# A change to a kernel

A Trainium2 kernel in Tile. Each change is traced through the code before it is run; then its result is given, and at the end why.

## The inputs

From the reference program:

~~~python
kernel_name = 'mk_decoder_postln_d1_seqx_r4_25ef60'
~~~

The reference program's inputs, by name, type and shape:

~~~text
x: float32 [32, 256, 256]
ctx_1024: float32 [32, 256, 256]
L0_attn_W_in: float32 [1024, 256]
L0_attn_b_in: float32 [1024]
L0_attn_conv_w: float32 [512, 1, 3]
L0_attn_conv_b: float32 [512]
L0_attn_W_x: float32 [96, 512]
L0_attn_W_dt: float32 [512, 64]
L0_attn_b_dt: float32 [512]
L0_attn_A_log: float32 [512, 16]
L0_attn_W_out: float32 [256, 512]
L0_attn_b_out: float32 [256]
L0_xattn_w_q: float32 [256, 256]
L0_xattn_b_q: float32 [256]
L0_xattn_w_k: float32 [256, 256]
L0_xattn_b_k: float32 [256]
L0_xattn_w_v: float32 [256, 256]
L0_xattn_b_v: float32 [256]
L0_xattn_w_o: float32 [256, 256]
L0_xattn_b_o: float32 [256]
L0_ffn_w1: float32 [8, 256, 704]
L0_ffn_w3: float32 [8, 256, 704]
L0_ffn_w2: float32 [8, 704, 256]
~~~

## The kernel

This version passes the check below. Parts that the changes do not touch are left out, as marked.

~~~python
from contextlib import ExitStack
import concourse.bass as bass
import concourse.tile as tile
from concourse import mybir
from concourse.masks import make_identity
from concourse._compat import with_exitstack
F32 = mybir.dt.float32
AF = mybir.ActivationFunctionType
ALU = mybir.AluOpType
AX = mybir.AxisListType
PSUM = bass.MemoryType.PSUM
DRAM = bass.MemoryType.DRAM
P = 128
B, L, D = 32, 256, 256
DI, NS, DTR = 512, 16, 64
NDC = DI // P
CHUNK = 64
NL = 8
DL = 16
NQ = NS // NL
GB = 2
STRIP = DL * GB
NBLK = DI // STRIP
NJ = P // STRIP
STEPS = B * NBLK
AHEAD = 3
HBUFS = 6
RING = 6
H, DK = 16, 16
NG = 4
XP = DTR + 1 + 2 * NS
E, FF = 8, 704
NFC = 6
CT = L // E
LANDING = 4.5
PATIENCE = 15.0
MARGIN = 0.5
EPS = 1e-5
class Clock:
    def __init__(self):
        self.at = {"PE": 0.0, "ACT": 0.0, "DVE": 0.0, "POOL": 0.0, "SP": 0.0}
        self.base = 0.0
        self.now = 0.0
    def spend(self, engine, us, after=0.0):
        self.at[engine] = max(self.at[engine], after, self.base) + us
        return self.at[engine] + 0.3
class Chain:
    def __init__(self, gen, lag):
        self.gen, self.lag, self.over = gen, lag, False
        self.ready, self.engine = 0.0, "SP"
    def time(self):
        t = self.ready() if callable(self.ready) else self.ready
        return t if t is None or self.engine != "DVE" else t + MARGIN
    def step(self, clock, base):
        clock.base = base
        try:
            self.ready, self.engine = next(self.gen)
        except StopIteration:
            self.over = True
def in_order(clock, chains):
    while True:
        live = [(c, c.time()) for c in chains if not c.over]
# ... lines 63 to 69 left out
        start, _, _, c = min(rivals, key=lambda x: x[1:3])
        clock.now = max(clock.now, start)
        c.step(clock, start)
@with_exitstack
def decoder_kernel(ctx: ExitStack, tc: tile.TileContext, a: dict, out: bass.AP):
    nc = tc.nc
    clock = Clock()
    spend = clock.spend
    cpool = ctx.enter_context(tc.tile_pool(name="const", bufs=1))
    dram = ctx.enter_context(tc.tile_pool(name="dram", bufs=1, space=DRAM))
    ident = cpool.tile([P, P], F32, name="ident")
    make_identity(nc, ident)
    power = cpool.tile([P, 2, 1], F32, name="power")
    nc.gpsimd.memset(power, -0.5)
    x2d = dram.tile([B, L, D], F32, name="x2d")
    ph = ctx
    ph.enter_context(tc.manual_schedule())
    wp = ph.enter_context(tc.tile_pool(name="w", bufs=1))
    keep = ph.enter_context(tc.tile_pool(name="keep", bufs=1))
    unit1 = ph.enter_context(tc.tile_pool(name="unit1", bufs=1))
    unit2 = ph.enter_context(tc.tile_pool(name="unit2", bufs=2))
    unit3 = ph.enter_context(tc.tile_pool(name="unit3", bufs=3))
    esp = ph.enter_context(tc.tile_pool(name="esp", bufs=4))
    ldp = ph.enter_context(tc.tile_pool(name="ldp", bufs=AHEAD + 1))
    hp = ph.enter_context(tc.tile_pool(name="hp", bufs=HBUFS))
    small = ph.enter_context(tc.tile_pool(name="small", bufs=4))
    bcd = ph.enter_context(tc.tile_pool(name="bcd", bufs=2, space=DRAM))
    ps_bu = ph.enter_context(tc.tile_pool(name="ps_bu", bufs=1, space=PSUM))
    ps_mm = ph.enter_context(tc.tile_pool(name="ps_mm", bufs=RING, space=PSUM))
    xs, x1s, cts = {}, {}, {}
    def load_x(b):
        xs[b] = unit2.tile([P, 2, D], F32, tag="x", name=f"x_{b}")
        nc.sync.dma_start(xs[b], a["x"][b].rearrange("(t p) d -> p t d", p=P))
        xs_at[b] = clock.now + LANDING
    def load_x1(b):
        x1s[b] = unit2.tile([P, 2, D], F32, tag="x1", name=f"x1_{b}")
        nc.sync.dma_start(x1s[b], a["x"][b].rearrange("(t p) d -> p t d", p=P))
    def load_ctx(b):
        cts[b] = unit1.tile([P, 2, L], F32, tag="ctxT", name=f"ctxT_{b}")
        nc.sync.dma_start(cts[b], a["ctxT"][b].rearrange("(k p) t -> p k t", p=P))
    def weight(name, rows, cols):
        t = wp.tile([P, rows // P, cols], F32, name=name)
        nc.sync.dma_start(t, a[name].rearrange("(k p) c -> p k c", p=P))
        return t
    def column(name, cols):
        t = wp.tile([P, cols], F32, name=name)
        nc.sync.dma_start(t, a[name])
        return t
    def row(name):
        t = wp.tile([P, D], F32, name=name)
        nc.sync.dma_start(t, a[name].partition_broadcast(P))
        return t
    w_in = weight("w_in", D, 2 * DI)
    b_in = column("b_in", 2 * NDC)
    conv_w = column("conv_w", NDC * 3)
    conv_b = column("conv_b", NDC)
    w_x = wp.tile([P, NDC, XP], F32, name="w_x")
    nc.gpsimd.memset(w_x[:, :, DTR : DTR + 1], 0.0)
    src = a["w_x"].rearrange("(k p) c -> p k c", p=P)
    nc.sync.dma_start(w_x[:, :, :DTR], src[:, :, :DTR])
    nc.sync.dma_start(w_x[:, :, DTR + 1 :], src[:, :, DTR:])
    w_dt = wp.tile([DTR + 1, DI], F32, name="w_dt")
    nc.sync.dma_start(w_dt[:DTR], a["w_dt"])
    for c in range(NDC):
        src = a["b_dt"][:, c : c + 1].rearrange("p o -> o p")
        nc.sync.dma_start(w_dt[DTR:, c * P : (c + 1) * P], src)
    one = wp.tile([P, 1], F32, name="one")
    nc.gpsimd.memset(one, 0.0)
    nc.gpsimd.memset(one[DTR : DTR + 1], 1.0)
    a_neg = wp.tile([P, NJ, GB, NDC * NQ], F32, name="a_neg")
    src = a["a_log"].rearrange("(j r g) (k n) -> j g k r n", r=DL, g=GB, n=NL)
    for k in range(NDC * NQ):
        for j in range(NJ):
            for g in range(GB):
                nc.sync.dma_start(a_neg[:, j, g, k : k + 1], src[j, g, k].unsqueeze(2))
    nc.scalar.preload_act_table_set("natural_log_exp_and_others")
    nc.scalar.activation(a_neg, a_neg, AF.Exp)
    nc.vector.tensor_scalar_mul(a_neg, a_neg, -1.0)
    b_out = row("b_out")
    w_k = weight("w_k", D, NG * P)
    b_k = column("b_k", NG)
    w_v = weight("w_v", D, D)
    w_out = weight("w_out", DI, D)
    w_q = weight("w_q", D, NG * P)
    b_q = column("b_q", NG)
    w_o = weight("w_o", D, D)
    b_o = row("b_o")
    b_v = wp.tile([P, 2, 1], F32, name="b_v")
    nc.sync.dma_start(b_v, a["b_v"].rearrange("(k p o) -> p k o", p=P, o=1))
    xpad = keep.tile([P, NDC, L + 2], F32, name="xpad")
    for i in range(2):
        nc.vector.tensor_scalar_mul(xpad[:, :, i], b_in[:, :NDC], -1.0)
    for k in range(3):
        t = small.tile([P, NDC], F32, tag="ln_st", name="tap_b")
        tap = conv_w.rearrange("p (c k) -> p c k", k=3)[:, :, k]
        nc.vector.tensor_tensor(t, b_in[:, :NDC], tap, ALU.mult)
        nc.vector.tensor_tensor(conv_b, conv_b, t, ALU.add)
    taps = keep.tile([P, NDC * 3, P], F32, name="taps")
# ... lines 168 to 170 left out
    for i in range(3):
        t = keep.tile([P, GB, NQ, L], F32, name=f"da_{i}")
        nc.gpsimd.memset(t, 0.0)
        das.append(t)
    sel_y = keep.tile([P, GB, STRIP], F32, name="sel_y")
    nc.gpsimd.memset(sel_y, 0.0)
    for g in range(GB):
        at = sel_y[:, g].rearrange("p (r g) -> p g r", g=GB)[:, g]
# ... lines 179 to 189 left out
    sel_b = keep.tile([XP - NS, NQ, P], F32, name="sel_b")
    nc.gpsimd.memset(sel_b, 0.0)
    nc.gpsimd.affine_select(
# ... lines 193 to 196 left out
        base=-DTR - 1,
        pattern=[[-NL, NQ], [0, DL], [-1, NL]],
        channel_multiplier=1,
    )
    v = keep.tile([P, 2, H, 32], F32, name="v")
    nc.gpsimd.memset(v, 0.0)
    nc.gpsimd.memset(v[:, :, :, DK : DK + 1], 1.0)
    mpad = keep.tile([P, 2, NG, P], F32, name="mpad")
    nc.gpsimd.memset(mpad, 0.0)
    asking = []
    free = [0.0] * RING
    def take(n, rank, t):
        asking.append(rank)
        def when():
            if len(free) < n or min(asking) < rank:
                return None
            return max(t, sorted(free)[n - 1])
        yield when, "PE"
        asking.remove(rank)
        free.sort()
        del free[:n]
    def done(n, t):
        free.extend(n * [t])
    def bank(name):
        return ps_mm.tile([P, 2 * L], F32, tag="mm", name=name)
    bv = unit1.tile([P, 2, P], F32, tag="xT", name="bv")
    nc.vector.tensor_copy(bv, b_v.to_broadcast([P, 2, P]))
    ps = bank("ps_bv")
    for k in range(2):
        nc.tensor.matmul(ps[:, :D], bv[:, k, :], w_o[:, k, :], start=(k == 0), stop=(k == 1))
    nc.vector.tensor_tensor(b_o, ps[:, :D], b_o, ALU.add)
    MM = 0.43
    EV = {1: 0.47, 2: 0.6, 4: 1.06}
    VE = {1: 0.41, 2: 0.69}
    GP = {1: 0.7, 2: 1.27, 4: 2.36}
    def layernorm(tiles, t):
        n = len(tiles)
        mv = small.tile([P, n, 2], F32, tag="ln_mv", name="ln_mv")
        for i, x in enumerate(tiles):
            st = small.tile([P, 6], F32, tag="ln_st", name="ln_st")
            nc.vector.bn_stats(st, x)
            nc.vector.bn_aggr(mv[:, i, :], st)
        yield spend("DVE", 0.6 * n, t), "POOL"
        rstd = small.tile([P, n, 1], F32, tag="ln_rstd", name="ln_rstd")
        nc.gpsimd.tensor_scalar_add(rstd, mv[:, :, 1:2], EPS)
        nc.gpsimd.tensor_tensor(rstd, rstd, power[:, :n, :], ALU.pow)
        off = small.tile([P, n, 1], F32, tag="ln_off", name="ln_off")
# ... lines 244 to 250 left out
        return spend("ACT", 0.6 * n)
    def transposes(src):
        ps = bank("ps_tr").rearrange("p (k t n) -> p k t n", k=2, t=2)
        for k in range(2):
            for t in range(2):
                nc.tensor.transpose(ps[:, k, t, :], src[:, t, k * P : (k + 1) * P], ident)
        return ps.rearrange("p k t n -> p k (t n)"), spend("PE", 0.6)
    def product(name, lefts, rights):
        ps = bank(name).rearrange("p (j n) -> p j n", j=2)
        for j in range(2):
            terms = list(zip(lefts(j), rights(j)))
            for k, (l, r) in enumerate(terms):
                nc.tensor.matmul(ps[:, j, :], l, r, start=(k == 0), stop=(k == len(terms) - 1))
        return ps, spend("PE", 2 * len(terms) * MM)
    def biased(dst, f, bias, ps, c2, first=0):
        for c in (2 * c2, 2 * c2 + 1):
            nc.scalar.activation(
                dst[:, c], ps[:, c % 2], f, bias=bias[:, first + c : first + c + 1]
            )
        return spend("ACT", 2 * EV[1])
    xs_at, xps, dds, sress, bcds, ygs, spread, silus = {}, {}, {}, {}, {}, {}, {}, []
    gated, stored = {}, []
    def exps():
        nc.scalar.preload_act_table_set("natural_log_exp_and_others")
        spend("ACT", 1.28)
    def pre(b):
        yield from take(1, 3, xs_at[b])
        ps, t = transposes(xs.pop(b))
        yield t, "ACT"
        xT = unit1.tile([P, 2, L], F32, tag="xT", name=f"xT_{b}")
        nc.scalar.copy(xT, ps)
        t = tx = spend("ACT", EV[2])
        done(1, t)
        def project(m2):
            return product(
                "ps_in",
                lambda j: [w_in[:, k, (2 * m2 + j) * P : (2 * m2 + j + 1) * P] for k in range(2)],
                lambda j: [xT[:, k, :] for k in range(2)],
            )
# ... lines 290 to 298 left out
        for m2, (ps, t) in enumerate(pss):
# ... lines 300 to 305 left out
        sres = unit3.tile([P, NDC, L], F32, tag="sres", name=f"sres_{b}")
        for m2 in range(2):
# ... lines 308 to 311 left out
            done(1, tg)
        yield from take(2, 3, t)
        pss = []
        for c2 in range(2):
            ps, t = product(
                "ps_conv",
                lambda j: [taps[:, 3 * (2 * c2 + j) + k, :] for k in range(3)],
                lambda j: [xpad[:, 2 * c2 + j, k : k + L] for k in range(3)],
            )
            pss.append(ps)
            yield t - 0.3, "PE" if c2 == 0 else "ACT"
        spend("ACT", 1.28)
        u = unit1.tile([P, NDC, L], F32, tag="u", name=f"u_{b}")
        for c2 in range(2):
            t = biased(u, AF.Silu, conv_b, pss[c2], c2)
            done(1, t)
        nc.scalar.activation(sres, sres, AF.Silu)
        spend("ACT", EV[4])
        sress[b] = sres
        while silus:
            silus.pop(0)()
        exps()
        yield from take(1, 3, t)
        ps = bank("ps_x")[:, :L]
        for k in range(NDC):
            nc.tensor.matmul(
                ps[:XP], w_x[:, k, :], u[:, k, :], start=(k == 0), stop=(k == NDC - 1)
            )
        yield spend("PE", NDC * MM), "ACT"
        xp = unit2.tile([P, L], F32, tag="xp", name=f"xp_{b}")
        nc.scalar.activation(xp[:XP], ps[:XP], AF.Identity, bias=one[:XP])
        t = spend("ACT", EV[1])
        done(1, t)
        xps[b] = xp
        bcds[b] = bcd.tile([NS, L], F32, tag="bcd", name=f"bcd_{b}")
# ... lines 347 to 359 left out
        z = unit1.tile([P, NDC, L], F32, tag="delta", name=f"delta_{b}")
        e = unit1.tile([P, NDC, L], F32, tag="e", name=f"ez_{b}")
        for c2, (ps, t) in enumerate(pss):
            cc = slice(2 * c2, 2 * c2 + 2)
            nc.scalar.activation(e[:, cc], ps, AF.Abs)
            nc.scalar.activation(z[:, cc], ps, AF.Relu)
            t = spend("ACT", 2 * EV[2], t)
            done(1, t)
        nc.scalar.activation(e, e, AF.Exp, scale=-1.0)
        yield spend("ACT", EV[4]), "POOL"
        for h in range(2):
            cc = slice(2 * h, 2 * h + 2)
            lost = unit1.tile([P, 2, L], F32, tag="xT", name=f"lost_{b}")
            nc.gpsimd.tensor_scalar(lost, e[:, cc], 1.0, -1.0, op0=ALU.add, op1=ALU.add)
            nc.gpsimd.tensor_tensor(lost, e[:, cc], lost, ALU.subtract)
            nc.gpsimd.tensor_tensor(z[:, cc], z[:, cc], lost, ALU.add)
            yield spend("POOL", 3 * GP[2]), "POOL" if h == 0 else "ACT"
        nc.scalar.activation(e, e, AF.Ln, bias=1.0)
        yield spend("ACT", EV[4]), "POOL"
        nc.gpsimd.tensor_tensor(z, z, e, ALU.add)
        yield spend("POOL", GP[4]), "POOL"
        while b >= 2 and b - 2 not in gated:
            yield lambda: gated.get(b - 2), "SP"
        dds[b] = bcd.tile([2, DI, L], F32, tag="dd", name=f"dd_{b}")
        nc.sync.dma_start(dds[b][0].rearrange("(c p) t -> p c t", p=P), z)
        load_c(b)
        nc.gpsimd.tensor_tensor(u, z, u, ALU.mult)
        t = spend("POOL", GP[4])
        yield t, "SP"
        nc.sync.dma_start(dds[b][1].rearrange("(c p) t -> p c t", p=P), u)
        spread[b] = t + 3.0
    def pres():
        for b in range(B):
            yield from pre(b)
        while silus:
            silus.pop(0)()
    loads, lds_at, c_bcs, b_bcs, das_of, bus, hs = {}, {}, {}, {}, {}, {}, {}
    decayed, recurred, summable = {}, {}, {}
    h_free = [0.0] * HBUFS
    def load_step(i):
        b, k = divmod(i, NBLK)
        t = ldp.tile([P, 2, GB, L], F32, tag="ld", name=f"ld_{b}_{k}")
        for s in range(2):
            src = dds[b][s, k * STRIP : (k + 1) * STRIP].rearrange("(r g) t -> r (g t)", g=GB)
            nc.sync.dma_start(
                t[:, s].rearrange("p g t -> p (g t)"),
                src.unsqueeze(1).to_broadcast([DL, NL, GB * L]),
            )
        loads[i] = t
        lds_at[i] = clock.now + LANDING
    def load_c(b):
        t = unit2.tile([P, NQ, L], F32, tag="c_bc", name=f"c_bc_{b}")
        for q in range(NQ):
            src = bcds[b][q * NL : (q + 1) * NL]
            nc.sync.dma_start(t[:, q], src.unsqueeze(0).to_broadcast([DL, NL, L]))
        c_bcs[b] = t
    def spread_b(b):
        t = ps_bu.tile([P, NQ, L], F32, tag="b_bc", name=f"b_bc_{b}")
        xp = xps.pop(b)
        for q in range(NQ):
            nc.tensor.matmul(t[:, q, :], sel_b[:, q, :], xp[: XP - NS], start=True, stop=True)
        b_bcs[b] = t, spend("PE", NQ * MM)
# ... lines 422 to 440 left out
    def scan():
        for i in range(AHEAD):
            yield lambda: spread.get(0), "SP"
            load_step(i)
        spread_b(0)
        for i in range(STEPS):
            b, k = divmod(i, NBLK)
            if i + AHEAD < STEPS:
                yield lambda: spread.get((i + AHEAD) // NBLK), "SP"
                load_step(i + AHEAD)
            yield max(lds_at[i], b_bcs[b][1], recurred.get(i - 1, 0.0) - 0.3 - MARGIN), "DVE"
            b_bc = b_bcs[b][0]
            for g in range(GB):
                if g:
                    yield t - 0.3 - MARGIN, "DVE"
                bu = ps_bu.tile([P, NQ, L], F32, tag="bu", name="bu")
                nc.vector.tensor_tensor(
                    bu, loads[i][:, 1, g].unsqueeze(1).to_broadcast([P, NQ, L]), b_bc, ALU.mult
                )
                t = spend("DVE", 0.66)
                if g == GB - 1:
                    del loads[i]
                    if k == NBLK - 1 and b + 1 < B:
                        yield t, "PE"
                        spread_b(b + 1)
                t -= 0.3 + MARGIN
                if g == 0:
                    yield lambda: (
                        max(t, decayed[i], min(h_free)) if i in decayed and h_free else None
                    ), "DVE"
                    h_free.sort()
                    del h_free[0]
                    h = hs[i] = hp.tile([P, GB, NQ, L], F32, tag="h", name="h")
                else:
                    yield t, "DVE"
                nc.vector.tensor_tensor_scan(
                    h[:, g].rearrange("p q t -> p (q t)"),
                    das_of[i][:, g].rearrange("p q t -> p (q t)"),
                    bu.rearrange("p q t -> p (q t)"),
                    0.0,
                    op0=ALU.mult,
                    op1=ALU.add,
                )
                t = spend("DVE", 1.17)
            del das_of[i]
            recurred[i] = t
    def weighted():
        for i in range(STEPS):
            yield lambda: recurred.get(i), "POOL"
            c_bc = c_bcs[i // NBLK].unsqueeze(1).to_broadcast([P, GB, NQ, L])
            nc.gpsimd.tensor_tensor(hs[i], hs[i], c_bc, ALU.mult)
            summable[i] = spend("POOL", GP[4])
    def sums():
        for i in range(NJ - 1, STEPS, NJ):
            b, c = i // NBLK, i % NBLK // NJ
            yield lambda: None if c == 0 and len(ygs) == 2 else summable.get(i), "PE"
            yield from take(1, 1, summable[i])
            y = bank("y")[:, :L]
            for g in range(GB):
                for q in range(NQ):
                    for j in range(NJ):
                        nc.tensor.matmul(
                            y[32 * j : 32 * j + 32, :],
                            sel_y[:, g, :],
                            hs[i - NJ + 1 + j][:, g, q, :],
                            start=(g == 0 and q == 0),
                            stop=(g == GB - 1 and q == NQ - 1),
                            tile_position=(0, 32 * j),
                            skip_group_check=True,
                        )
            t = spend("PE", GB * NQ * MM + 0.3)
            h_free.extend(NJ * [t])
            for j in range(NJ):
                del hs[i - j]
            yield t, "DVE"
            if c == 0:
                ygs[b] = unit2.tile([P, NDC, L], F32, tag="yg", name=f"yg_{b}")
            nc.vector.tensor_tensor(ygs[b][:, c, :], y, sress[b][:, c, :], ALU.mult)
            t = spend("DVE", VE[1])
            done(1, t)
            if c == NDC - 1:
                gated[b] = t
    kts, x1Ts, attended, oSs, ending = {}, {}, [], [], []
    def keys():
        for b in range(B):
            load_ctx(b)
            t0 = clock.now + LANDING
            yield lambda: max(t0, attended[-1] if b else 0.0) if len(attended) >= b else None, "PE"
            ctxT = cts.pop(b)
            kT = unit1.tile([P, NG, L], F32, tag="kT", name=f"kT_{b}")
            for g2 in range(2):
                yield from take(1, 4, t0)
                ps, t = product(
                    "ps_qk",
                    lambda j: [
                        w_k[:, k, (2 * g2 + j) * P : (2 * g2 + j + 1) * P] for k in range(2)
                    ],
                    lambda j: [ctxT[:, k, :] for k in range(2)],
                )
                yield t, "ACT"
                t = biased(kT, AF.Identity, b_k, ps, g2)
                done(1, t)
            yield from take(1, 4, t0)
            ps, t = product(
                "ps_v",
                lambda t: [ctxT[:, k, t * P : (t + 1) * P] for k in range(2)],
                lambda t: [w_v[:, k, :] for k in range(2)],
            )
            yield t, "ACT"
            nc.scalar.copy(v[:, :, :, :DK], ps.rearrange("p t (h d) -> p t h d", d=DK))
            t = spend("ACT", EV[2])
            done(1, t)
            kts[b] = kT, t
    def mixes():
        for b in range(B):
            if b >= 2:
                yield lambda: stored[b - 2] + 3.0 if len(stored) >= b - 1 else None, "SP"
            load_x1(b)
            yield clock.now + LANDING, "POOL"
            x1 = x1s[b]
            nc.gpsimd.tensor_tensor(
                x1, x1, b_out.unsqueeze(1).to_broadcast([P, 2, D]), ALU.add
            )
            spend("POOL", GP[2])
            yield lambda: gated.get(b), "PE"
            yield from take(1, 2, gated[b])
            yg = ygs.pop(b)
            ps, t = product(
                "ps_out",
                lambda t: [yg[:, k, t * P : (t + 1) * P] for k in range(NDC)],
                lambda t: [w_out[:, k, :] for k in range(NDC)],
            )
            yield t, "DVE"
            nc.vector.tensor_tensor(x1, ps, x1, ALU.add)
            t = spend("DVE", VE[2])
            done(1, t)
            t = yield from layernorm([x1[:, t, :] for t in range(2)], t)
            yield lambda: None if x1Ts else t, "PE"
            yield from take(1, 2, t)
            ps, t = transposes(x1)
            yield t, "ACT"
            x1T = unit1.tile([P, 2, L], F32, tag="x1T", name=f"x1T_{b}")
            nc.scalar.copy(x1T, ps)
            t = spend("ACT", EV[2])
            done(1, t)
            x1Ts[b] = x1T, t
            yield t, "POOL"
            nc.gpsimd.tensor_tensor(x1, x1, b_o.unsqueeze(1).to_broadcast([P, 2, D]), ALU.add)
            spend("POOL", GP[2])
    def attn(b):
        yield lambda: x1Ts[b][1] if b in x1Ts else None, "PE"
        x1, (x1T, tx) = x1s.pop(b), x1Ts[b]
        qT = unit1.tile([P, NG, L], F32, tag="qT", name=f"qT_{b}")
        for g2 in range(2):
            yield from take(1, 2, tx)
            ps, t = product(
                "ps_qk",
                lambda j: [w_q[:, k, (2 * g2 + j) * P : (2 * g2 + j + 1) * P] for k in range(2)],
                lambda j: [x1T[:, k, :] for k in range(2)],
            )
            yield t, "ACT"
            tq = biased(qT, AF.Identity, b_q, ps, g2)
            done(1, tq)
        del x1Ts[b]
        yield lambda: max(tq, kts[b][1]) if b in kts else None, "PE"
        kT = kts.pop(b)[0]
        def scores(g, left, right):
            ss = [bank("s").rearrange("p (t n) -> p t n", t=2) for _ in range(4)]
            for t in range(2):
                for j in range(4):
                    r = 32 * j
                    nc.tensor.matmul(
                        ss[j][:, t, :],
                        left[r : r + 32, g, t * P : (t + 1) * P],
                        right[r : r + 32, g, :],
                        start=True,
                        stop=True,
                    )
            return ss, spend("PE", 2 * MM + 0.5)
        t = tq
        for g in range(NG):
            yield from take(4, 2, tq)
            ss, ts = scores(g, qT, kT)
            for j, s in enumerate(ss):
                yield ts, "DVE"
                nc.vector.tensor_reduce(mpad[:, :, g, 32 * j + DK], s, AX.X, ALU.max)
                t = spend("DVE", VE[2])
                done(1, t)
        for g2 in range(2):
            yield from take(1, 2, t)
            ps = bank("ps_m").rearrange("p (j t n) -> p j t n", j=2, t=2)
            for j in range(2):
                for n in range(2):
                    nc.tensor.transpose(ps[:, j, n, :], mpad[:, n, 2 * g2 + j, :], ident)
            yield spend("PE", 0.6), "DVE"
            q2 = qT[:, 2 * g2 : 2 * g2 + 2, :]
            nc.vector.tensor_tensor(q2, q2, ps.rearrange("p j t n -> p j (t n)"), ALU.subtract)
            tq = spend("DVE", VE[2])
            done(1, tq)
        def attend(g, ess):
            oT = bank("ps_oT")[:, :L]
            for k in range(2):
                for j in range(4):
                    nc.tensor.matmul(
                        oT[32 * j : 32 * j + 32, :],
                        v[:, k, 4 * g + j, :],
                        ess[j][:, k, :],
                        start=(k == 0),
                        stop=(k == 1),
                        tile_position=(0, 32 * j),
                        skip_group_check=True,
                    )
            return oT, spend("PE", 2 * MM + 0.3)
        last, oS, te = None, None, 0.0
        for g in range(NG + 1):
            if g < NG:
                yield from take(4, 2, tq)
                ss, ts = scores(g, kT, qT)
            if g:
                yield from take(1, 0, te)
                oT, to = attend(g - 1, last)
            if g < NG:
                ess = []
                for s in ss:
                    yield ts, "ACT"
                    es = esp.tile([P, 2, L], F32, tag="es", name="es")
                    nc.scalar.activation(es, s, AF.Exp, scale=1.0 / DK**0.5)
                    ess.append(es)
                    te = spend("ACT", EV[2])
                    done(1, te)
                last = ess
            else:
                attended.append(to)
            if g:
                if g % 2:
                    yield lambda: None if oSs else to, "ACT"
                    oS = unit1.tile([P, 2, L], F32, tag="oT", name="oS")
                else:
                    yield to, "ACT"
                nc.scalar.copy(oS[:, (g - 1) % 2, :], oT)
                t = spend("ACT", EV[1])
                done(1, t)
            if g and g % 2 == 0:
                oSs.append((oS, t))
        ending.append(x1)
    def finishes():
        for b in range(B):
            yield from finish(b)
    def finish(b):
        att = unit1.tile([P, 2, H, DK], F32, tag="att", name=f"att_{b}")
        HH = H // 2
        for g2 in range(2):
# ... lines 693 to 702 left out
            rec = small.tile([P, 2, HH, 1], F32, tag="rec", name="rec")
# ... lines 704 to 714 left out
        ps, t = transposes(att.rearrange("p t h d -> p t (h d)"))
        yield t, "ACT"
        aT = unit1.tile([P, 2, L], F32, tag="aT", name=f"aT_{b}")
# ... lines 718 to 721 left out
        ps, t = product(
            "ps_o",
            lambda t: [aT[:, k, t * P : (t + 1) * P] for k in range(2)],
            lambda t: [w_o[:, k, :] for k in range(2)],
        )
# ... lines 727 to 734 left out
    def attns():
        for b in range(B):
            yield from attn(b)
    REST = FF - (NFC - 1) * P
    FOUR = P // CT
    LATE = 2
    UNITS = [
# ... lines 742 to 747 left out
    class Buffers:
        def __init__(self, own):
            self.own, self.units = own, []
            self.free = {"w13": [0.0, 0.0], "w2": [0.0] if own else 3 * [0.0]}
        def w13(self):
            if self.own:
                t = unit2.tile([P, 2, FF], F32, tag="w13", name="w13")
                return [t[:, k] for k in range(2)]
            return [ldp.tile([P, FF], F32, tag="ld", name="w13y") for _ in range(2)]
        def w2(self):
            if self.own:
                t = unit1.tile([P, NFC, D], F32, tag="w2", name="w2")
                return [t[:, :3], t[:, 3:]]
            return [hp.tile([P, 3, D], F32, tag="h", name="w2y") for _ in range(2)]
        def h(self, u, n):
            m = 2 * L // n
            if self.own:
                t = unit1.tile([P, 3 * m, n], F32, tag="h_ff", name=f"h_{u}")
                return [t[:, b * m : b * m + m, :] for b in range(3)]
            return [
                unit1.tile([P, m, n], F32, tag=tag, name=f"h_{tag}_{u}")
                for tag in ("u", "delta", "e")
            ]
        def x(self, u):
            pool, tag = (unit2, "xe") if self.own else (unit3, "sres")
            return pool.tile([P, 2, D], F32, tag=tag, name=f"xe_{u}")
        def xT(self, u):
            tag = "x2T" if self.own else "xT"
            return unit1.tile([P, 2, 2, P], F32, tag=tag, name=f"x2T_{u}")
    def fetches(bufs, kind):
        n = 0
        yield lambda: 0.0 if bufs.own or len(gated) == B else None, "SP"
        while todo or n < len(bufs.units):
            if n == len(bufs.units):
# ... lines 782 to 801 left out
    def rows_of(t, u, j):
        (b, e) = UNITS[u][0][j], UNITS[u][1][j]
        return t[b : b + FOUR, CT * e : CT * (e + 1), :]
    def load_xe(bufs, u):
        xes[u] = bufs.x(u)
        for j in range(2):
            nc.sync.dma_start(xes[u][:, j, :], rows_of(x2d, u, j))
        x_at[u] = clock.now + LANDING
    def input_of(u):
        last = UNITS[u][0][1] + FOUR - 1
        return stored[last] + 3.0 if len(stored) > last else None
    def expert_unit(bufs, u, follower):
# ... lines 814 to 818 left out
        FS = [(e, f) for e in ee for f in range(NFC - 1)] + [(e, NFC - 1) for e in ee]
# ... lines 820 to 824 left out
        ps = bank("ps_xe").rearrange("p (k e n) -> p k e n", k=2, e=2)
# ... lines 826 to 831 left out
        tx = spend("ACT", EV[2])
# ... lines 833 to 848 left out
        def weights(which, b):
            need = [(u, which, FS[m_in * b + i][0]) for i in range(m_in)]
            return lambda: max(w_at[x] for x in need) if all(x in w_at for x in need) else None
        def parts(b):
            if m_in * b + m_in <= len(FS) - len(ee):
                return [(P, 0, m_in)]
            return [(P, 0, m_in - len(ee)), (REST, m_in - len(ee), m_in)]
# ... lines 856 to 871 left out
        def silu():
            for b in range(3):
                for m, i, j in parts(b):
                    nc.scalar.activation(h[b][:m, i:j, :], h[b][:m, i:j, :], AF.Silu)
            th.append(spend("ACT", 2.4))
# ... lines 877 to 931 left out
    def units(bufs):
        n = 0
        while todo or n < len(bufs.units):
            yield lambda: 0.0 if n < len(bufs.units) or not todo else None, "SP"
            if n < len(bufs.units):
                u = bufs.units[n]
                n += 1
                follower = lambda: bufs.units[n] if n < len(bufs.units) else None
                yield from expert_unit(bufs, u, follower)
    load_x(0)
    xs_at[0] = LANDING
    chains = [
        Chain(decays(), -3.0),
        Chain(weighted(), -2.0),
        Chain(scan(), 0.0),
        Chain(sums(), 0.0),
        Chain(mixes(), -3.0),
        Chain(attns(), -3.0),
        Chain(finishes(), -3.0),
        Chain(pres(), 1.0),
        Chain(keys(), 1.5),
    ]
    for own in (True, False):
        bufs = Buffers(own)
        chains += [Chain(fetches(bufs, "w13"), 0.0), Chain(fetches(bufs, "w2"), 0.0)]
        chains += [Chain(units(bufs), 3.0)]
    in_order(clock, chains)
def _laid_out(i):
    import numpy as np
    def heads(w):
        p = np.zeros((H, 32) + w.shape[1:], w.dtype)
        p[:, :DK] = w.reshape((H, DK) + w.shape[1:])
        return p
    def columns(v):
        v = v.reshape(-1, P, int(np.prod(v.shape[1:], dtype=int)))
        return v.transpose(1, 0, 2).reshape(P, -1)
    b_k = heads(i["L0_xattn_b_k"])
# ... lines 969 to 994 left out
def kernel(**inputs):
# ... lines 996 to 1000 left out
    for name, v in _laid_out({k: np.asarray(v) for k, v in inputs.items()}).items():
        v = np.ascontiguousarray(v)
        arrays[f"in_{name}"] = v
        aps[name] = nc.dram_tensor(
            f"in_{name}", v.shape, mybir.dt.from_np(v.dtype), kind="ExternalInput"
        ).ap()
    out = nc.dram_tensor("out", (B, L, D), F32, kind="ExternalOutput").ap()
# ... lines 1008 to 1012 left out
~~~

## The check

Each version is built for the chip and then run in the instruction-level simulator with its race detector on. The run must end, and the outputs must be finite and agree with the reference within bounds. A version can fail by a data race, a semaphore race, a deadlock, NaN or inf, wrong values, a read of memory that it has not written, or a refusal by the build. The simulator fills memory that was never written with NaN and refuses most reads of bytes that still belong to an earlier tile. Tile gives a tile its slot at its first write; tiles of one tag take their slots in the order in which the code first writes them, while other ready work may be reordered; a deadlock over slots is found when the kernel is built. The race detector takes semaphore waits and drains, with what follows from them, as order. Queue order serves between TensorE's matmuls and transposes, except in the row-tile case below; on another engine it does not order a compute instruction's write after an earlier compute instruction's read, whatever the distance. It also counts as data races, when nothing orders them, two engines on one PSUM bank and 32-partition quadrant, reads included; two matmuls from different row tiles of one tiling mode into one bank and quadrant; and two Pool instructions in which different Q7 cores both read or both write the same 16 partitions, the cores being counted from each operand's start partition. A wait on an engine's compute instruction covers its earlier compute instructions. Most reads of SBUF or PSUM bytes last written under another tensor's name are refused, padding included.

## Change 1, to the kernel above

~~~diff
--- before.py
+++ after.py
@@ -25,7 +25,7 @@
 STEPS = B * NBLK
 AHEAD = 3
 HBUFS = 6
-RING = 6
+RING = 5
 H, DK = 16, 16
 NG = 4
 XP = DTR + 1 + 2 * NS
@@ -119,6 +119,19 @@
         t = wp.tile([P, D], F32, name=name)
         nc.sync.dma_start(t, a[name].partition_broadcast(P))
         return t
+    def heads(n):
+        w = wp.tile([P, 2, D], F32, name="w_" + n)
+        src = a["w_" + n].rearrange("(k p) (h c) -> p k h c", p=P, c=32)
+        for k in range(2):
+            dst = w[:, k].rearrange("p (h c) -> p h c", c=DK)
+            nc.sync.dma_start(dst, src[:, k, :, :DK])
+        bias = wp.tile([P, 2], F32, name="b_" + n)
+        for h in range(H):
+            r = DK * (h % 8)
+            j = 32 * (h % 4)
+            src = a["b_" + n][j : j + DK, h // 4 : h // 4 + 1]
+            nc.sync.dma_start(bias[r : r + DK, h // 8 : h // 8 + 1], src)
+        return w, bias
     w_in = weight("w_in", D, 2 * DI)
     b_in = column("b_in", 2 * NDC)
     conv_w = column("conv_w", NDC * 3)
@@ -146,12 +159,10 @@
     nc.scalar.activation(a_neg, a_neg, AF.Exp)
     nc.vector.tensor_scalar_mul(a_neg, a_neg, -1.0)
     b_out = row("b_out")
-    w_k = weight("w_k", D, NG * P)
-    b_k = column("b_k", NG)
+    w_k, b_k = heads("k")
     w_v = weight("w_v", D, D)
     w_out = weight("w_out", DI, D)
-    w_q = weight("w_q", D, NG * P)
-    b_q = column("b_q", NG)
+    w_q, b_q = heads("q")
     w_o = weight("w_o", D, D)
     b_o = row("b_o")
     b_v = wp.tile([P, 2, 1], F32, name="b_v")
@@ -201,8 +212,10 @@
     v = keep.tile([P, 2, H, 32], F32, name="v")
     nc.gpsimd.memset(v, 0.0)
     nc.gpsimd.memset(v[:, :, :, DK : DK + 1], 1.0)
-    mpad = keep.tile([P, 2, NG, P], F32, name="mpad")
-    nc.gpsimd.memset(mpad, 0.0)
+    kT = keep.tile([P, NG, L], F32, name="kT")
+    nc.gpsimd.memset(kT, 1.0)
+    qT = keep.tile([P, NG, L], F32, name="qT")
+    tops = keep.tile([P, 2, H], F32, name="tops")
     asking = []
     free = [0.0] * RING
     def take(n, rank, t):
@@ -215,6 +228,12 @@
         asking.remove(rank)
         free.sort()
         del free[:n]
+    def more(n):
+        if sum(t <= clock.now for t in free) < n or len(asking) > 1 and min(asking) < 2:
+            return 0
+        free.sort()
+        del free[:n]
+        return n
     def done(n, t):
         free.extend(n * [t])
     def bank(name):
@@ -225,7 +244,7 @@
     for k in range(2):
         nc.tensor.matmul(ps[:, :D], bv[:, k, :], w_o[:, k, :], start=(k == 0), stop=(k == 1))
     nc.vector.tensor_tensor(b_o, ps[:, :D], b_o, ALU.add)
-    MM = 0.43
+    MM = 0.47
     EV = {1: 0.47, 2: 0.6, 4: 1.06}
     VE = {1: 0.41, 2: 0.69}
     GP = {1: 0.7, 2: 1.27, 4: 2.36}
@@ -268,7 +287,7 @@
                 dst[:, c], ps[:, c % 2], f, bias=bias[:, first + c : first + c + 1]
             )
         return spend("ACT", 2 * EV[1])
-    xs_at, xps, dds, sress, bcds, ygs, spread, silus = {}, {}, {}, {}, {}, {}, {}, []
+    xs_at, xps, dds, sress, bcds, ygs, us, spread, silus = {}, {}, {}, {}, {}, {}, {}, {}, []
     gated, stored = {}, []
     def exps():
         nc.scalar.preload_act_table_set("natural_log_exp_and_others")
@@ -321,16 +340,20 @@
             pss.append(ps)
             yield t - 0.3, "PE" if c2 == 0 else "ACT"
         spend("ACT", 1.28)
-        u = unit1.tile([P, NDC, L], F32, tag="u", name=f"u_{b}")
+        u = unit2.tile([P, NDC, L], F32, tag="u", name=f"u_{b}")
         for c2 in range(2):
             t = biased(u, AF.Silu, conv_b, pss[c2], c2)
             done(1, t)
+        us[b] = u, t
         nc.scalar.activation(sres, sres, AF.Silu)
         spend("ACT", EV[4])
         sress[b] = sres
         while silus:
             silus.pop(0)()
         exps()
+    def sizes(b):
+        yield lambda: us[b][1] if b in us else None, "PE"
+        u, t = us[b]
         yield from take(1, 3, t)
         ps = bank("ps_x")[:, :L]
         for k in range(NDC):
@@ -367,13 +390,12 @@
             done(1, t)
         nc.scalar.activation(e, e, AF.Exp, scale=-1.0)
         yield spend("ACT", EV[4]), "POOL"
-        for h in range(2):
-            cc = slice(2 * h, 2 * h + 2)
-            lost = unit1.tile([P, 2, L], F32, tag="xT", name=f"lost_{b}")
-            nc.gpsimd.tensor_scalar(lost, e[:, cc], 1.0, -1.0, op0=ALU.add, op1=ALU.add)
-            nc.gpsimd.tensor_tensor(lost, e[:, cc], lost, ALU.subtract)
-            nc.gpsimd.tensor_tensor(z[:, cc], z[:, cc], lost, ALU.add)
-            yield spend("POOL", 3 * GP[2]), "POOL" if h == 0 else "ACT"
+        for c in range(NDC):
+            lost = unit1.tile([P, L], F32, tag="lost", name=f"lost_{b}")
+            nc.gpsimd.tensor_scalar(lost, e[:, c], 1.0, -1.0, op0=ALU.add, op1=ALU.add)
+            nc.gpsimd.tensor_tensor(lost, e[:, c], lost, ALU.subtract)
+            nc.gpsimd.tensor_tensor(z[:, c], z[:, c], lost, ALU.add)
+            yield spend("POOL", 3 * GP[1]), "POOL" if c < NDC - 1 else "ACT"
         nc.scalar.activation(e, e, AF.Ln, bias=1.0)
         yield spend("ACT", EV[4]), "POOL"
         nc.gpsimd.tensor_tensor(z, z, e, ALU.add)
@@ -388,8 +410,13 @@
         yield t, "SP"
         nc.sync.dma_start(dds[b][1].rearrange("(c p) t -> p c t", p=P), u)
         spread[b] = t + 3.0
+        del us[b]
+    def steps():
+        for b in range(B):
+            yield from sizes(b)
     def pres():
         for b in range(B):
+            yield lambda: 0.0 if len(us) < 2 else None, "PE"
             yield from pre(b)
         while silus:
             silus.pop(0)()
@@ -450,40 +477,32 @@
                 load_step(i + AHEAD)
             yield max(lds_at[i], b_bcs[b][1], recurred.get(i - 1, 0.0) - 0.3 - MARGIN), "DVE"
             b_bc = b_bcs[b][0]
-            for g in range(GB):
-                if g:
-                    yield t - 0.3 - MARGIN, "DVE"
-                bu = ps_bu.tile([P, NQ, L], F32, tag="bu", name="bu")
-                nc.vector.tensor_tensor(
-                    bu, loads[i][:, 1, g].unsqueeze(1).to_broadcast([P, NQ, L]), b_bc, ALU.mult
-                )
-                t = spend("DVE", 0.66)
-                if g == GB - 1:
-                    del loads[i]
-                    if k == NBLK - 1 and b + 1 < B:
-                        yield t, "PE"
-                        spread_b(b + 1)
-                t -= 0.3 + MARGIN
-                if g == 0:
-                    yield lambda: (
-                        max(t, decayed[i], min(h_free)) if i in decayed and h_free else None
-                    ), "DVE"
-                    h_free.sort()
-                    del h_free[0]
-                    h = hs[i] = hp.tile([P, GB, NQ, L], F32, tag="h", name="h")
-                else:
-                    yield t, "DVE"
-                nc.vector.tensor_tensor_scan(
-                    h[:, g].rearrange("p q t -> p (q t)"),
-                    das_of[i][:, g].rearrange("p q t -> p (q t)"),
-                    bu.rearrange("p q t -> p (q t)"),
-                    0.0,
-                    op0=ALU.mult,
-                    op1=ALU.add,
-                )
-                t = spend("DVE", 1.17)
-            del das_of[i]
-            recurred[i] = t
+            bu = ps_bu.tile([P, GB, NQ, L], F32, tag="bu", name="bu")
+            nc.vector.tensor_tensor(
+                bu,
+                loads[i][:, 1].unsqueeze(2).to_broadcast([P, GB, NQ, L]),
+                b_bc.unsqueeze(1).to_broadcast([P, GB, NQ, L]),
+                ALU.mult,
+            )
+            t = spend("DVE", 1.23)
+            if k == NBLK - 1 and b + 1 < B:
+                yield t, "PE"
+                spread_b(b + 1)
+            t -= 0.3 + MARGIN
+            yield lambda: max(t, decayed[i], min(h_free)) if i in decayed and h_free else None, "DVE"
+            del loads[i]
+            h_free.sort()
+            del h_free[0]
+            h = hs[i] = hp.tile([P, GB, NQ, L], F32, tag="h", name="h")
+            nc.vector.tensor_tensor_scan(
+                h.rearrange("p g q t -> p (g q t)"),
+                das_of.pop(i).rearrange("p g q t -> p (g q t)"),
+                bu.rearrange("p g q t -> p (g q t)"),
+                0.0,
+                op0=ALU.mult,
+                op1=ALU.add,
+            )
+            recurred[i] = spend("DVE", 2.29)
     def weighted():
         for i in range(STEPS):
             yield lambda: recurred.get(i), "POOL"
@@ -508,7 +527,7 @@
                             tile_position=(0, 32 * j),
                             skip_group_check=True,
                         )
-            t = spend("PE", GB * NQ * MM + 0.3)
+            t = spend("PE", GB * NQ * MM + 0.1)
             h_free.extend(NJ * [t])
             for j in range(NJ):
                 del hs[i - j]
@@ -521,25 +540,31 @@
             if c == NDC - 1:
                 gated[b] = t
     kts, x1Ts, attended, oSs, ending = {}, {}, [], [], []
+    def spread_heads(dst, flat):
+        for g in range(NG):
+            for j in range(4):
+                h = 4 * g + j
+                r = DK * (h % 8)
+                nc.sync.dma_start(dst[32 * j : 32 * j + DK, g, :], flat[r : r + DK, h // 8, :])
     def keys():
         for b in range(B):
             load_ctx(b)
             t0 = clock.now + LANDING
             yield lambda: max(t0, attended[-1] if b else 0.0) if len(attended) >= b else None, "PE"
             ctxT = cts.pop(b)
-            kT = unit1.tile([P, NG, L], F32, tag="kT", name=f"kT_{b}")
-            for g2 in range(2):
-                yield from take(1, 4, t0)
-                ps, t = product(
-                    "ps_qk",
-                    lambda j: [
-                        w_k[:, k, (2 * g2 + j) * P : (2 * g2 + j + 1) * P] for k in range(2)
-                    ],
-                    lambda j: [ctxT[:, k, :] for k in range(2)],
-                )
-                yield t, "ACT"
-                t = biased(kT, AF.Identity, b_k, ps, g2)
-                done(1, t)
+            yield from take(1, 4, t0)
+            ps, t = product(
+                "ps_qk",
+                lambda j: [w_k[:, k, j * P : (j + 1) * P] for k in range(2)],
+                lambda j: [ctxT[:, k, :] for k in range(2)],
+            )
+            yield t, "ACT"
+            flat = unit1.tile([P, 2, L], F32, tag="k_flat", name=f"k_flat_{b}")
+            tk = biased(flat, AF.Identity, b_k, ps, 0)
+            done(1, tk)
+            yield tk, "SP"
+            spread_heads(kT, flat)
+            tk = clock.now + LANDING
             yield from take(1, 4, t0)
             ps, t = product(
                 "ps_v",
@@ -550,7 +575,7 @@
             nc.scalar.copy(v[:, :, :, :DK], ps.rearrange("p t (h d) -> p t h d", d=DK))
             t = spend("ACT", EV[2])
             done(1, t)
-            kts[b] = kT, t
+            kts[b] = max(t, tk)
     def mixes():
         for b in range(B):
             if b >= 2:
@@ -590,53 +615,61 @@
     def attn(b):
         yield lambda: x1Ts[b][1] if b in x1Ts else None, "PE"
         x1, (x1T, tx) = x1s.pop(b), x1Ts[b]
-        qT = unit1.tile([P, NG, L], F32, tag="qT", name=f"qT_{b}")
-        for g2 in range(2):
-            yield from take(1, 2, tx)
-            ps, t = product(
-                "ps_qk",
-                lambda j: [w_q[:, k, (2 * g2 + j) * P : (2 * g2 + j + 1) * P] for k in range(2)],
-                lambda j: [x1T[:, k, :] for k in range(2)],
-            )
-            yield t, "ACT"
-            tq = biased(qT, AF.Identity, b_q, ps, g2)
-            done(1, tq)
+        yield from take(1, 2, tx)
+        ps, t = product(
+            "ps_qk",
+            lambda j: [w_q[:, k, j * P : (j + 1) * P] for k in range(2)],
+            lambda j: [x1T[:, k, :] for k in range(2)],
+        )
+        yield t, "ACT"
+        flat = unit1.tile([P, 2, L], F32, tag="q_flat", name=f"q_flat_{b}")
+        tq = biased(flat, AF.Identity, b_q, ps, 0)
+        done(1, tq)
+        yield tq, "SP"
+        spread_heads(qT, flat)
+        tq = clock.now + LANDING
         del x1Ts[b]
-        yield lambda: max(tq, kts[b][1]) if b in kts else None, "PE"
-        kT = kts.pop(b)[0]
-        def scores(g, left, right):
-            ss = [bank("s").rearrange("p (t n) -> p t n", t=2) for _ in range(4)]
+        yield lambda: max(tq, kts[b]) if b in kts else None, "PE"
+        def scores(heads, left, right, n):
+            ss = [bank("s").rearrange("p (t n) -> p t n", t=2) for _ in heads]
             for t in range(2):
-                for j in range(4):
-                    r = 32 * j
+                for h, s in zip(heads, ss):
+                    g, r = h // 4, 32 * (h % 4)
                     nc.tensor.matmul(
-                        ss[j][:, t, :],
-                        left[r : r + 32, g, t * P : (t + 1) * P],
-                        right[r : r + 32, g, :],
+                        s[:, t, :],
+                        left[r : r + n, g, t * P : (t + 1) * P],
+                        right[r : r + n, g, :],
                         start=True,
                         stop=True,
                     )
-            return ss, spend("PE", 2 * MM + 0.5)
-        t = tq
-        for g in range(NG):
-            yield from take(4, 2, tq)
-            ss, ts = scores(g, qT, kT)
-            for j, s in enumerate(ss):
+            return ss, spend("PE", 2 * MM + 0.2)
+        h = 0
+        while h < H:
+            yield from take(2, 2, tq)
+            n = 2 + more(2 if h % 4 == 0 else 0)
+            ss, ts = scores(range(h, h + n), qT, kT, DK)
+            for s in ss:
                 yield ts, "DVE"
-                nc.vector.tensor_reduce(mpad[:, :, g, 32 * j + DK], s, AX.X, ALU.max)
+                nc.vector.tensor_reduce(tops[:, :, h], s, AX.X, ALU.max)
                 t = spend("DVE", VE[2])
                 done(1, t)
-        for g2 in range(2):
-            yield from take(1, 2, t)
-            ps = bank("ps_m").rearrange("p (j t n) -> p j t n", j=2, t=2)
-            for j in range(2):
-                for n in range(2):
-                    nc.tensor.transpose(ps[:, j, n, :], mpad[:, n, 2 * g2 + j, :], ident)
-            yield spend("PE", 0.6), "DVE"
-            q2 = qT[:, 2 * g2 : 2 * g2 + 2, :]
-            nc.vector.tensor_tensor(q2, q2, ps.rearrange("p j t n -> p j (t n)"), ALU.subtract)
-            tq = spend("DVE", VE[2])
-            done(1, tq)
+                h += 1
+        yield from take(1, 2, t)
+        ps = bank("ps_m")[: 2 * H, :P]
+        nc.tensor.transpose(ps, tops.rearrange("p t h -> p (t h)"), ident)
+        yield spend("PE", 0.2), "ACT"
+        rows = unit1.tile([2 * H, P], F32, tag="rows", name=f"rows_{b}")
+        nc.scalar.activation(rows, ps, AF.Identity, scale=-1.0)
+        t = spend("ACT", 0.35)
+        done(1, t)
+        yield t, "SP"
+        for t in range(2):
+            for g in range(NG):
+                for j in range(4):
+                    h = t * H + 4 * g + j
+                    r = 32 * j + DK
+                    nc.sync.dma_start(qT[r : r + 1, g, t * P : (t + 1) * P], rows[h : h + 1, :])
+        tq = clock.now + LANDING
         def attend(g, ess):
             oT = bank("ps_oT")[:, :L]
             for k in range(2):
@@ -650,17 +683,18 @@
                         tile_position=(0, 32 * j),
                         skip_group_check=True,
                     )
-            return oT, spend("PE", 2 * MM + 0.3)
+            return oT, spend("PE", 2 * MM + 0.15)
         last, oS, te = None, None, 0.0
         for g in range(NG + 1):
-            if g < NG:
-                yield from take(4, 2, tq)
-                ss, ts = scores(g, kT, qT)
-            if g:
-                yield from take(1, 0, te)
-                oT, to = attend(g - 1, last)
-            if g < NG:
-                ess = []
+            ess = []
+            while g < NG and len(ess) < 4:
+                yield from take(2, 2, tq)
+                n = 2 + more(0 if ess else 2)
+                h = 4 * g + len(ess)
+                ss, ts = scores(range(h, h + n), kT, qT, DK + 1)
+                if g and not ess:
+                    yield from take(1, 0, te)
+                    oT, to = attend(g - 1, last)
                 for s in ss:
                     yield ts, "ACT"
                     es = esp.tile([P, 2, L], F32, tag="es", name="es")
@@ -668,8 +702,10 @@
                     ess.append(es)
                     te = spend("ACT", EV[2])
                     done(1, te)
-                last = ess
-            else:
+            last, before = ess, last
+            if g == NG:
+                yield from take(1, 2, te)
+                oT, to = attend(g - 1, before)
                 attended.append(to)
             if g:
                 if g % 2:
@@ -766,7 +802,7 @@
                 return [t[:, b * m : b * m + m, :] for b in range(3)]
             return [
                 unit1.tile([P, m, n], F32, tag=tag, name=f"h_{tag}_{u}")
-                for tag in ("u", "delta", "e")
+                for tag in ("delta", "e", "k_flat")
             ]
         def x(self, u):
             pool, tag = (unit2, "xe") if self.own else (unit3, "sres")
@@ -949,6 +985,7 @@
         Chain(attns(), -3.0),
         Chain(finishes(), -3.0),
         Chain(pres(), 1.0),
+        Chain(steps(), 0.5),
         Chain(keys(), 1.5),
     ]
     for own in (True, False):
~~~

### Trace

**1. The hunks, in order.**
- `RING` goes from 6 to 5: the "mm" PSUM ring.
- `heads(n)` is new. It loads `w_k`/`w_q` as [P,2,256] and the biases as [P,2], replacing [P,2,512] and [P,4].
- `mpad` goes. `kT` and `qT` become fixed `keep` tiles, and `tops` [P,2,16] is new.
- `more(n)` takes extra bank tokens. `MM` and several time estimates change.
- `pre` is split: `us[b] = u, t` hands over to `sizes(b)`, run by the new chain `steps`. `u` moves to `unit2`, and `lost` gets its own tag.
- `pres` waits on `len(us) < 2`, and `del us[b]` ends `sizes`.
- `scan`: one product and one recurrence per step, with `bu` [P,2,2,256].
- `keys`/`attn`: flat projections, `spread_heads` DMAs, maxima moved into row `DK` of `qT` by DMA, scores over 16 or 17 rows.
- The `attend` order changes. `Buffers.h` uses the tags "delta", "e", "k_flat".

**2. PSUM space.** `b_bc` is 2·256·4 = 2 KiB, one bank. `bu` is 2·2·256·4 = 4 KiB, two banks. The ring has 5. The sum is 1+2+5 = 8 banks, which is exactly what the Trainium skill gives per partition.

**3. SBUF growth.** `w_k`/`w_q` save 4 KiB and `mpad` saves 4 KiB. `u` adds 4, `k_flat` and `q_flat` add 4 together, `lost` adds 1, and `rows` plus `tops` about 0.6. `kT` and `qT` only change pool. The net is about +1.6 KiB. The full total cannot be formed from the printed lines.

**4. `heads`.** `src[:, k, :, :DK]` is [128,16,16], and `dst` is [128,16,16]. Head h lands at column 16h, that is chunk h//8, partition 16·(h%8). The bias for h=5 comes from rows 32..47, column 1 of the padded array, and goes to partitions 80..95, column 0. For h=15 it is rows 96..111, column 3, to 112..127, column 1. All 128 rows of both columns are written. `biased(flat, ..., 0)` reads columns 0 and 1 only.

**5. `kT`, `qT`, `rows`.** Could a score read unwritten rows? The first pass reads `r : r + 16`, which `spread_heads` writes. The second pass reads 17 rows: `kT` row 16 holds 1.0 from `nc.gpsimd.memset(kT, 1.0)`, and `qT` row 16 is written by the `rows` DMAs. Row index `h = t * H + 4 * g + j` matches `tops.rearrange("p t h -> p (t h)")`: for t=1, g=3, j=3 it is 31. The scale of -1.0 gives minus the maximum. Reads and writers agree.

**6. `kT` reuse.** `spread_heads(kT, flat)` for batch b is traced only after `len(attended) >= b`, and `attended` grows after the last scores of batch b-1. The dependency tracking then sees those earlier reads.

**7. Score banks and `es`.** Each head has its own bank, so different row tiles do not meet in one. With n=2, heads (0,1) then (2,3) are handled; with n=4 all at once. `attend(g-1, last)` is traced before the first `es` of group g, so the four `es` slots are already fully read in trace order. At g=4, `before` holds group 3.

**8. `scan`.** The product has one PSUM input (`b_bc`); the recurrence has one PSUM input (`bu`). Does state carry from g=0 into g=1? The old recurrence already ran across q=0 into q=1 with one initial value, so it relied on a zero decay at t=0. The `da` tiles are zeroed over all g. The `decays` writes are left out. `del loads[i]` comes after the wait for `i in decayed`.

**9. `pre` against `sizes`: slots of `u`.** `pre(b)` begins when `len(us) < 2`. With `pre(b-1)` done, at most b-1 is in `us`, so `sizes(b-2)` is complete and the slot of `u_{b-2}` has had its last reader traced. Two slots suffice.

**10. The same question for `sres`.** `sres = unit3.tile([P, NDC, L], F32, tag="sres", ...)` stays in `pre` with three slots. `sres_b` takes the slot of `sres_{b-3}`, whose last read is `nc.vector.tensor_tensor(ygs[b][:, c, :], y, sress[b][:, c, :], ALU.mult)` at c=3; `gated` is set right after.

Before the change, `pre(b)` could only start once `pre(b-1)` had ended, and that ended after `while b >= 2 and b - 2 not in gated`. So `gated[b-3]` was set before `sres_b`, and three slots were exactly enough.

After the change that wait sits in `sizes`. By the printed lines `pre(b)` needs only `sizes(b-2)` complete, which guarantees only `gated[b-4]`. By those lines three `sres` tiles (b-3, b-2, b-1) could then all be alive when `pre(b)` writes a fourth.

**11. Does it happen by the clock?** Take b=4. `pre(4)` starts when `sizes(2)` ends, and `sizes(2)` waits only for `gated[0]`. Batch 1 then has 16 scan steps at about 1.23+2.29 µs of DVE each, some 56 µs plus other DVE work, before `gated[1]`. The Pool work of one `sizes` is 4·2.1+2·2.36, about 13 µs beside `weighted`, so it finishes within a batch and thereafter meets the gate early. `pre(4)` needs roughly 10 µs to reach `sres_4`. Its lag is only 1.0, so it is traced in the middle of batch 1.

Could a late `sizes(b-2)` hide this? It must end before `load_step` asks for batch b-2, three steps before batch b-3 ends, so only a narrow coincidence would.

**12. The consequence.** `nc.scalar.activation(sres, sres, AF.Silu)`, and presumably the hidden evacuations before it, run on ScalarE. The kernel is under `tc.manual_schedule()`, taken here as trace order per engine. The first write of `sres_4` needs the release of `sres_1`, which needs the remaining `y` products of batch 1. Those need the recurrences, which need decays; decay exponentials of later steps would be traced behind that write on ScalarE, a strict FIFO by the Trainium skill. Batch 1's reads wait on work behind the write, and the write waits on the reads. That is a cycle over slots. Lines left out in `pre` and `decays` could hold another wait or engine; the old code needed none there.

**13. Remaining places.** The "k_flat" tag is shared with late expert units. `keys(31)` follows attention 30, about a batch before the `gated` count reaches B plus the fetch time, so it normally precedes them. With RING 5, `attn` may hold four banks and ask for one at rank 0; whether a hidden `take` elsewhere holds a bank while asking is not printed.

**14. Weighing.** Layout, maxima, PSUM space and operands trace clean. The one fault found is that no printed line keeps the order between `gated[b-3]` and `sres_b`, met from about batch 3 or 4 on in the modelled schedule. The forecast is a slot deadlock found by the build, with the hidden `pre` lines as the main doubt.

Verdict before the run: it deadlocks (chance of passing: 17 in 100).

### Result

The version deadlocked.

~~~text
DeadlockException: Deadlock detected!
Tile k_flat_30_25480 (needed by I-25481, InstActivation from kernel.py::286) is waiting for a slot of tag 'k_flat' of pool 'unit1' (bufs=1); all of that tag's slots are held by h_k_flat_24_25309.
If the tiles on a line above must be live at the same time, raise bufs= for their tag or give some of them another tag.
  line 1045, in kernel: with tile.TileContext(nc) as tc:
~~~

## Trying a fix

The message has `k_flat_30`, the keys of batch 30, written by the activation in `biased`, waiting for the single `k_flat` slot that `h_k_flat_24`, a buffer of expert unit 24, holds. The change put `"k_flat"` into `Buffers.h` in place of `"u"`. Late units wait only for `len(gated) == B`, while `keys` waits for attention, which trails `gated`; step 13's "normally precedes" fails here. The waiting activation likely stands ahead of work that unit 24 still needs, so the slot cannot come free. The third late buffer needs a tag whose batch users are all traced once every batch is gated. `u` is one: `sizes(31)` reads it before the scan of batch 31. Its slots now lie in `unit2`. Delaying the late units until the last keys would also serve, but would reorder the schedule.

~~~diff
--- before.py
+++ after.py
@@ -802,6 +802,6 @@
                 return [t[:, b * m : b * m + m, :] for b in range(3)]
             return [
-                unit1.tile([P, m, n], F32, tag=tag, name=f"h_{tag}_{u}")
-                for tag in ("delta", "e", "k_flat")
+                pool.tile([P, m, n], F32, tag=tag, name=f"h_{tag}_{u}")
+                for pool, tag in ((unit1, "delta"), (unit1, "e"), (unit2, "u"))
             ]
         def x(self, u):
~~~

`k_flat` then belongs to `keys` alone. A late buffer holds 512 floats, 2 KiB, and a `u` slot holds 4 KiB, so no space is added; two slots only loosen the order between units. The modelled clock ignores tags, so the traced order stays. The build got as far as batch 30, which speaks against the `sres` cycle of step 10. A remaining risk is a race or wrong value that only the simulator, not yet reached, can show. Chance of passing: 77 in 100.

The patched version passed the check.

The run confirms that the third late buffer fits `u`; the patched version was not run on a chip. The patch cures the fault and gives up only the reuse of `k_flat` as a late buffer. "Late units wait only for `len(gated) == B`" is too narrow: `input_of`, whose call is in left-out lines, also asks `len(stored) > last`; neither held unit 24 back until the keys of batch 30 were traced. Where the blocked activation stands against unit 24's work rests on left-out lines of `expert_unit`.

## Why change 1 failed

A tag with one slot serves its users in the order of their first writes, as the check's text says; a user let in early must not need work behind the next user. Before the change the late buffers took "u", "delta" and "e", whose decoder users are all traced before `gated[31]`: that needs `spread[31]`, set after their last use. The wait for `gated` bounds that chain and not `keys`.

On a chip. The build stops while the instructions are being ordered, so no program exists and nothing reaches a chip.

The trace in hindsight. The outcome was foreseen by a wrong cause. Step 13 held the real pair and dismissed it: "about a batch before the `gated` count reaches B" and "it normally precedes them" do not hold, since the keys even of batch 30 came after a late unit's buffer.

Step 12's "That is a cycle over slots" and step 14's "met from about batch 3 or 4 on" are not borne out: the patched version keeps the same `sres` lines and passes. Step 14's "The one fault found" therefore picked the wrong one. Steps 11 and 12 rested on modelled times and on left-out lines of `pre` and `decays`. By the printed lines step 10 holds, in that none of them guarantees the order it names; the cycle that the try lays to step 10 is drawn in step 12. The counts in steps 2 to 4 recount correctly.

To carry over. When a buffer moves to another tag, list every writer of that tag. Check that the gate admitting the new user bounds the chain that owns the tag, not merely another chain that usually runs later, or else that the new user's slot can come free without any work that stands behind the next writer waiting for it.
